# A change to a kernel

A Trainium2 kernel in raw Bass. Each change is traced through the code before it is run; then its result is given, and at the end why.

## The inputs

From the reference program:

~~~python
kernel_name = 'mk_dlrm_tower_d1_rec_r8_072e66'
~~~

The reference program's inputs, by name, type and shape:

~~~text
dense_ctx: float32 [1024, 16]
ids: int32 [1024, 32]
tbl_0: float32 [125000, 16]
tbl_1: float32 [12500, 16]
tbl_2: float32 [1250, 16]
tbl_3: float32 [1000, 16]
tbl_4: float32 [1250, 16]
tbl_5: float32 [125000, 16]
tbl_6: float32 [12500, 16]
tbl_7: float32 [1250, 16]
tbl_8: float32 [1250, 16]
tbl_9: float32 [1000, 16]
tbl_10: float32 [1250, 16]
tbl_11: float32 [12500, 16]
tbl_12: float32 [125000, 16]
tbl_13: float32 [1250, 16]
tbl_14: float32 [12500, 16]
tbl_15: float32 [12500, 16]
tbl_16: float32 [12500, 16]
tbl_17: float32 [1000, 16]
tbl_18: float32 [1250, 16]
tbl_19: float32 [1250, 16]
tbl_20: float32 [1000, 16]
tbl_21: float32 [1000, 16]
tbl_22: float32 [1250, 16]
tbl_23: float32 [1000, 16]
tbl_24: float32 [12500, 16]
tbl_25: float32 [125000, 16]
tbl_26: float32 [1000, 16]
tbl_27: float32 [12500, 16]
tbl_28: float32 [1000, 16]
tbl_29: float32 [1000, 16]
tbl_30: float32 [1000, 16]
tbl_31: float32 [12500, 16]
W_top1: float32 [208, 512]
b_top1: float32 [512]
W_top2: float32 [512, 256]
b_top2: float32 [256]
W_top3: float32 [256, 1]
L0_rec_W0: float32 [32, 32, 64]
L0_rec_W1: float32 [32, 64, 64]
L0_rec_W2: float32 [32, 64, 64]
~~~

## The kernel

This version passes the check below. Parts that the changes do not touch are left out, as marked.

~~~python
from contextlib import ExitStack
import concourse.bass as bass
from concourse import mybir
F32 = mybir.dt.float32
I32 = mybir.dt.int32
ALU = mybir.AluOpType
ACT = mybir.ActivationFunctionType
# ... lines 8 to 14 stand in the diff
NAT, SWP = 0, 1
def cin_tower(nc, dense_t, ids, tables, w0, w1, w2, wt1, bt1, wt2, bt2, wt3, out):
    DENSE, B = dense_t.shape
    M, H, K = w0.shape
    D = tables[0].shape[1]
    TILES = B // P
    HALVES = 2
    ND = D // HALVES
    N = ND * P
    NH = N // 2
    ROW = D * P
    CH = M // 4
    PAIRS = CH // 2
    CH0 = (M // 2) * M // P
    PAIRS0 = CH0 // 2
    EXTRA = P // (M // 2)
    NE = N // EXTRA
    F1 = wt1.shape[1]
# ... lines 33 to 38 stand in the diff
    def pool_pairs(b):
        return (3,) if b == 0 else (0, 1, 2)
    def l1_phases(b):
        return (NAT, SWP) if b == 0 else (SWP, NAT)
    def l1_dve(b):
        return [(v, j) for v in l1_phases(b) for j in range(PAIRS) if not (v == NAT and j in pool_pairs(b))]
    def l2_dve():
        return [(v, j) for v in (NAT, SWP) for j in range(PAIRS)]
    def l1_order(b):
        if b == 0:
            return [(NAT, 0), (NAT, 1), (NAT, 2), (SWP, 0), (SWP, 1), (SWP, 2), (NAT, 3), (SWP, 3)]
        return [(NAT, 0), (NAT, 1), (SWP, 0), (NAT, 2), (SWP, 1), (SWP, 2), (SWP, 3), (NAT, 3)]
    z_before = {}
    count = 0
    for i in range(PAIRS0):
        z_before[0, 0, i] = count
# ... lines 55 to 66 left out
    zp_before = {}
# ... lines 68 to 72 left out
    def l1_phase_end(b, v):
        return max(z_before[1, b, w, j] for w, j in l1_dve(b) if w == v) + 1
    def l0_end(b):
        return z_before[0, b, PAIRS0 - 1] + 1
    def l2_phase_end(b, v):
# ... lines 78 to 89 stand in the diff
        def ps(name, shape):
            return ctx.enter_context(nc.psum_tensor(name, shape, F32))
        def sem(name):
            return ctx.enter_context(nc.semaphore(name))
        x0t = nc.dram_tensor("x0t", [TILES * 2 * M, ROW], F32, kind="Internal")
        w0h = nc.dram_tensor("w0h", [M * 2 * H, K], F32, kind="Internal")
        w0m = nc.dram_tensor("w0m", [2 * M * H, K], F32, kind="Internal")
        x0b = [sb(f"x0b_{s}", [P, CH, N]) for s in range(HALVES)]
        x0_rep = sb("x0_rep", [P, N])
        x0_rot = sb("x0_rot", [P, CH0, N])
        x0_lo = sb("x0_lo", [P, NE])
        x0_hi = sb("x0_hi", [P, NE])
        z_dve = sb("z_dve", [P, Z_SLOTS, 2, N])
# ... lines 103 to 109 stand in the diff
        w_symb = z_pool[:, 0, 0, 0:CH0 * K].rearrange("p (c k) -> p c k", k=K)
        diag_scale = sb("diag_scale", [P, 1])
        extra_mask = sb("extra_mask", [P, EXTRA])
        w_ex = sb("w_ex", [P, K])
        w_exb = sb("w_exb", [P, K])
# ... lines 115 to 117 left out
        wt1_in = [z_pool[0:wt1_rows[i], 1, i, 0:F1] for i in range(2)]
        wt2_in = z_pool[:, 2, 0, 0:JC1 * F2].rearrange("p (c j) -> p c j", j=F2)
        wt1_s = [sb(f"wt1_{i}", [wt1_rows[i], JC1, P]) for i in range(2)]
        wt2_s = sb("wt2_s", [P, JC1, JC2, P])
        wt3_s = sb("wt3_s", [P, JC2])
# ... lines 123 to 129 stand in the diff
        h2 = sb("h2", [P, JC2, P])
        y_row = sb("y_row", [1, P])
        acc = [ps(f"acc{i}", [P, NH]) for i in range(3)]
        xq = [ps(f"xq{i}", [P, N]) for i in range(2)]
        psm = ps("psm", [P, 512])
        ids_in = sem("ids_in")
        dense_in = sem("dense_in")
# ... lines 137 to 142 left out
        x0b_in = [[sem(f"x0b_in_{s}_{half}") for half in range(2)] for s in range(HALVES)]
        rep_in = sem("rep_in")
        rot_in = [sem(f"rot_in_{i}") for i in range(PAIRS0)]
        ext_in = sem("ext_in")
        x0t0_written = [sem(f"x0t0_written_{g}") for g in range(GRP)]
        x0t_written = sem("x0t_written")
        out_written = sem("out_written")
# ... lines 150 to 156 stand in the diff
        mask_ready = sem("mask_ready")
        w_summed = sem("w_summed")
        w_ready = sem("w_ready")
        z_made = sem("z_made")
        z_used = sem("z_used")
        zp_made = sem("zp_made")
        zp_used = sem("zp_used")
        ze_made = sem("ze_made")
        ze_used = sem("ze_used")
        x1_ready = [sem("x1_nat_ready"), sem("x1_swp_ready")]
        x2_ready = [sem("x2_nat_ready"), sem("x2_swp_ready")]
        rep_ready = sem("rep_ready")
        xs_ready = sem("xs_ready")
        zacc_set = [sem(f"zacc{l}_set") for l in range(3)]
        zacc_added = [sem(f"zacc{l}_added") for l in range(3)]
        z_summed = sem("z_summed")
        zsum_ready = sem("zsum_ready")
        h1_done = sem("h1_done")
        h1_relu = sem("h1_relu")
        h2_done = sem("h2_done")
# ... lines 177 to 236 stand in the diff
                    for r in range(4):
                        sp.dma_start(w_cin[l][Q * r:Q * r + Q, v, :, :],
                                     bass.AP(w.tensor, r * K * K + (r + v) % 2 * Q * K,
                                             [[K, Q], [4 * K * K, CH], [1, K]])).then_inc(w_in, 16)
            load_dense(0)
# ... lines 242 to 283 stand in the diff
                nc.gpsimd.tensor_tensor(z_pool[:, k % ZP_SLOTS, :, :], x0b[b % 2][:, 2 * j:2 * j + 2, :],
                                        xs[:, :].unsqueeze(1).broadcast_to([P, 2, N]), ALU.mult).then_inc(zp_made, 1)
            def extra(b):
                pool.wait_ge(ext_in, 32 * (b + 1))
                if b > 0:
                    pool.wait_ge(ze_used, b)
                nc.gpsimd.tensor_tensor(z_extra[:, :], x0_lo[:, :], x0_hi[:, :], ALU.mult).then_inc(ze_made, 1)
# ... lines 291 to 299 left out
            gather_later(GATHER_FIRST - 6, GATHER_FIRST)
            pool.wait_ge(w_summed, 2)
            pool.wait_ge(mlp_ordered, 3)
            for b in range(BLOCKS):
# ... lines 304 to 343 stand in the diff
            nc.vector.tensor_reduce(extra_mask[:, :], ident[:, :].rearrange("p (m e) -> p e m", e=EXTRA),
                                    AXIS_X, ALU.add).then_inc(mask_ready, 1)
            nc.vector.tensor_tensor(sel[:, :], ident[:, 0:K], ident[:, K:2 * K], ALU.add).then_inc(mask_ready, 1)
            dve.wait_ge(mask_ready, 3)
            nc.vector.tensor_scalar(diag_scale[:, :], diag_scale[:, :], -0.5, 1.0, ALU.mult, ALU.add).then_inc(mask_ready, 1)
            dve.wait_ge(w0_in, (3 + CH0) * 16)
            nc.vector.tensor_tensor(w_ex[:, :], w_ex[:, :], w_exb[:, :], ALU.add).then_inc(w_summed, 1)
            nc.vector.tensor_tensor(w_sym[:, :, :], w_sym[:, :, :], w_symb[:, :, :], ALU.add).then_inc(w_summed, 1)
            dve.wait_ge(w_summed, 2)
            dve.wait_ge(mask_ready, 4)
            nc.vector.tensor_scalar(w_sym[:, 0, :], w_sym[:, 0, :], diag_scale[:, 0:1], None, ALU.mult).then_inc(w_ready, 1)
            nc.vector.tensor_tensor(w_extra[:, :, :], w_ex[:, :].unsqueeze(1).broadcast_to([P, EXTRA, K]),
# ... lines 356 to 377 stand in the diff
                for half in range(2):
                    for side in range(2):
                        ins = nc.scalar.activation(out_tile[K * half:K * half + K, NH * side:NH * side + NH],
                                                   acc[l][K * side:K * side + K, :], ACT.Relu)
                ins.then_inc(ready, 1)
            def spread_swp(out_tile, l, ready):
                for r in range(4):
                    for side in range(2):
                        row = K * side + (r + 1) % 2 * Q
# ... lines 387 to 429 stand in the diff
                                          [[P, P], [P * P, g1 - g0], [1, P]]),
                                  emb_t[:, g0:g1, :]).then_inc(written, 16)
            def move_first_tile(g0, g1):
                for g in range(g0, g1):
                    act.wait_ge(emb_transposed, g + 1)
                    ins = nc.scalar.copy(emb_t[:, g, :], psm[:, P * g:P * g + P])
# ... lines 436 to 451 stand in the diff
                nc.scalar.copy(zsum[1][0:K, :], psm[0:K, P:2 * P]).then_inc(zsum_ready, 1)
            def h1_out(t):
                act.wait_ge(h1_done, t + 1)
                for jc in range(JC1):
                    nc.scalar.activation(h1[:, jc, :], psm[:, P * jc:P * jc + P], ACT.Relu,
                                         bias=bt1_s[:, jc:jc + 1]).then_inc(h1_relu, 1)
            def h2_out(t):
                act.wait_ge(h2_done, t + 1)
                for jc in range(JC2):
                    ins = nc.scalar.activation(h2[:, jc, :], psm[:, P * jc:P * jc + P], ACT.Relu,
                                               bias=bt2_s[:, jc:jc + 1])
# ... lines 463 to 473 stand in the diff
                act.dma_start(bass.AP(w0m, rep0 * M * H * K, [[H * K, M], [1, H * K]]),
                              w0.rearrange("m h k -> m (h k)")).then_inc(w0_copied, 16)
            act.wait_ge(w0_copied, 64)
            act.dma_start(w_ex[:, :], bass.AP(w0h, (M // 2) * K,
                                              [[(2 * H + 1) * K, M // 2], [0, EXTRA], [1, K]])).then_inc(w0_in, 16)
            act.dma_start(w_exb[:, :], bass.AP(w0m, (M // 2) * H * K,
                                               [[(H + 1) * K, M // 2], [0, EXTRA], [1, K]])).then_inc(w0_in, 16)
            act.dma_start(w_sym[:, :, :],
                          bass.AP(w0h, 0, [[(2 * H + 1) * K, M], [CH0 * K, 4], [1, CH0 * K]])).then_inc(w0_in, 16)
# ... lines 483 to 493 left out
            for i in range(2):
                nc.scalar.copy(wt1_s[i][:, :, :],
                               wt1_in[i].rearrange("p (f c) -> p c f", c=JC1)).then_inc(mlp_ordered, 1)
# ... lines 497 to 555 stand in the diff
                        ins = nc.tensor.matmul(acc[l][K * side:K * side + K, :], weights[c],
# ... lines 557 to 618 stand in the diff
                                               start=i == 0, stop=i == 1)
# ... lines 620 to 626 stand in the diff
                                               h1[:, c, :], start=c == 0, stop=c == JC1 - 1)
# ... lines 628 to 634 stand in the diff
                ins.then_inc(y_done, 1)
            def keep_warm(n):
# ... lines 637 to 674 stand in the diff
            mlp3(TILES - 1)
N_TABLES = 32
def kernel(**inputs):
# ... lines 678 to 683 left out
    def dram(name, transposed=False):
        a = _np.ascontiguousarray(_np.asarray(inputs[name]).T if transposed else inputs[name])
        arrays[f"in_{name}_dram"] = a
        return nc.dram_tensor(f"in_{name}_dram", a.shape, _mybir.dt.from_np(a.dtype), kind="ExternalInput").ap()
    tables = [dram(f"tbl_{f}") for f in range(N_TABLES)]
# ... lines 689 to 693 left out
~~~

## The check

Each version is built for the chip and then run in the instruction-level simulator with its race detector on. The run must end, and the outputs must be finite and agree with the reference within bounds. A version can fail by a data race, a semaphore race, a deadlock, NaN or inf, wrong values, a read of memory that it has not written, or a refusal by the build. The simulator fills memory that was never written with NaN and refuses most reads of bytes that still belong to an earlier tile.

## Change 1, to the kernel above

~~~diff
--- before.py
+++ after.py
@@ -8,7 +8,7 @@
 AXIS_X = mybir.AxisListType.X
 P = 128
 Q = 32
-GATHER_FIRST, GATHER_BLOCK = 22, 20
+GATHER_FIRST, GATHER_SECOND, GATHER_BLOCK = 22, 26, 16
 Z_SLOTS = 5
 ZP_SLOTS = 3
 WARM_L0, WARM_FIRST_X = 7, 5
@@ -33,6 +33,7 @@
     F2 = wt2.shape[1]
     JC1, JC2 = F1 // P, F2 // P
     GRP = M * D // P
+    HG, HM, HALF = GRP // 2, M // 2, GRP // 2 * P
     BLOCKS = TILES * HALVES
     LAST = BLOCKS - 1
     assert M == 32 and K == 64 and HALVES == 2
@@ -78,12 +79,15 @@
         return z_before[2, b, v, PAIRS - 1] + 1
     def zp_end(b):
         return zp_before[b, pool_pairs(b)[-1]] + 1
-    ps_steps = [("T", 0)]
-    for b in range(BLOCKS):
-        t = b // 2
-        names = [("Z", t - 1), ("T", t + 1), ("M1", t - 1)] if b % 2 == 0 else [("M2", t - 1), ("M3", t - 1)]
-        ps_steps += [(name, tile) for name, tile in names if 0 <= tile < TILES]
-    ps_steps += [(name, TILES - 1) for name in ("Z", "M1", "M2", "M3")]
+    PER_TILE = z_before[2, 5, NAT, 0] - z_before[2, 3, NAT, 0]
+    ZP_PER_TILE = zp_before[4, 0] - zp_before[2, 0]
+    assert PER_TILE % Z_SLOTS == 0 and ZP_PER_TILE % ZP_SLOTS == 0
+    def blk(t, k):
+        return 2 * t + k if isinstance(t, int) else 2 + k
+    def since(t, per_tile):
+        return 0 if isinstance(t, int) else per_tile * (t - 1)
+    def is_last(t, k):
+        return isinstance(t, int) and 2 * t + k == LAST
     with ExitStack() as ctx:
         def sb(name, shape, dt=F32):
             return ctx.enter_context(nc.sbuf_tensor(name, shape, dt))
@@ -103,7 +107,8 @@
         z_pool = sb("z_pool", [P, ZP_SLOTS, 2, N])
         z_extra = sb("z_extra", [P, NE])
         xs = sb("xs", [P, N])
-        zacc = [[sb(f"zacc{l}_{i}", [P, NH]) for i in range(2)] for l in range(3)]
+        zrelu = [sb(f"zrelu{l}", [P, NH]) for l in range(3)]
+        zacc = [sb(f"zacc{l}", [P, NH]) for l in range(3)]
         zsum = [sb("zsum01", [2 * K, P]), sb("zsum2_dense", [K + DENSE, P])]
         sel = sb("sel", [P, K])
         w_sym = sb("w_sym", [P, CH0, K])
@@ -123,7 +128,7 @@
         bt1_s = sb("bt1_s", [P, JC1])
         bt2_s = sb("bt2_s", [P, JC2])
         ids_all = sb("ids_all", [P, TILES, M], I32)
-        emb = [sb(f"emb{i}", [P, M * D]) for i in range(2)]
+        emb = sb("emb", [P, M * D])
         emb_t = sb("emb_t", [P, GRP, P])
         ident = sb("ident", [P, P])
         h1 = sb("h1", [P, JC1, P])
@@ -150,7 +155,7 @@
         ident_zeroed = sem("ident_zeroed")
         ident_ready = sem("ident_ready")
         gathered0 = [sem(f"gathered0_{g}") for g in range(GRP)]
-        gathered = [sem(f"gathered_{i}") for i in range(2)]
+        gathered = [sem(f"gathered_half{i}") for i in range(2)]
         emb_transposed = sem("emb_transposed")
         emb0_copied = sem("emb0_copied")
         emb_copied = sem("emb_copied")
@@ -177,60 +182,71 @@
         h2_relu = sem("h2_relu")
         y_done = sem("y_done")
         y_copied = sem("y_copied")
-        def x0b_ready(b, j):
-            s, half = b % 2, j // 2
+        def x0b_ready(t, s, j):
             first = 2 * 4 * 16 if s == 0 else 4 * 16
-            return x0b_in[s][half], first + 4 * 16 * (b // 2)
-        def bank(phase):
-            return xq[phase % 2]
-        def acc_done(l, b):
+            return x0b_in[s][j // 2], 4 * 16 * t + first
+        def bank(k, i):
+            return xq[(k + i) % 2]
+        def l1_made(t, k, v):
+            return z_made, l1_phase_end(blk(t, k), v) + since(t, PER_TILE)
+        def l0_made(t, k):
+            return z_made, l0_end(blk(t, k)) + since(t, PER_TILE)
+        def l2_made(t, k, v):
+            return z_made, l2_phase_end(blk(t, k), v) + since(t, PER_TILE)
+        def pool_made(t, k):
+            return zp_made, zp_end(blk(t, k)) + since(t, ZP_PER_TILE)
+        def acc_done(l, t, k):
             if l == 0:
-                return ze_used, b + 1
+                return ze_used, 2 * t + k + 1
+            b = blk(t, k)
             if l == 1:
                 v, j = l1_order(b)[-1]
-                return z_used, z_before[1, b, v, j] + 1
-            return z_used, l2_phase_end(b, SWP)
-        def ps_step_read(i):
-            name, t = ps_steps[i]
-            if name == "T":
-                return (emb0_copied, GRP) if t == 0 else (emb_copied, t)
-            if name == "Z":
-                return zsum_ready, t + 1
-            if name == "M1":
-                return h1_relu, JC1 * (t + 1)
-            if name == "M2":
-                return h2_relu, t + 1
-            return y_copied, t + 1
+                return z_used, z_before[1, b, v, j] + 1 + since(t, PER_TILE)
+            return z_used, l2_phase_end(b, SWP) + since(t, PER_TILE)
         block = ctx.enter_context(nc.Block())
         @block.sync
         def _(sp):
-            def x0_rows(b, row, dims, col=0):
-                t, s = b // 2, b % 2
-                return bass.AP(x0t, t * (2 * M * ROW) + (row * ROW + s * N + col), dims)
-            def load_x0b(b, c0, c1):
+            def x0_rows(t, s, row, dims):
+                return bass.AP(x0t, t * (2 * M * ROW) + (row * ROW + s * N), dims)
+            def load_x0b(t, s, c0, c1):
                 for r in range(4):
-                    sp.dma_start(x0b[b % 2][Q * r:Q * r + Q, c0:c1, :],
-                                 x0_rows(b, r + 4 * c0, [[0, Q], [4 * ROW, c1 - c0], [1, N]])
-                                 ).then_inc(x0b_in[b % 2][c0 // (CH // 2)], 16)
-            def load_l0(b):
-                sp.dma_start(x0_rep[:, :], x0_rows(b, 0, [[ROW, M], [0, 4], [1, N]])).then_inc(rep_in, 16)
+                    sp.dma_start(x0b[s][Q * r:Q * r + Q, c0:c1, :],
+                                 x0_rows(t, s, r + 4 * c0, [[0, Q], [4 * ROW, c1 - c0], [1, N]])
+                                 ).then_inc(x0b_in[s][c0 // (CH // 2)], 16)
+            def load_l0(t, s):
+                sp.dma_start(x0_rep[:, :], x0_rows(t, s, 0, [[ROW, M], [0, 4], [1, N]])).then_inc(rep_in, 16)
                 for c in range(CH0):
-                    sp.dma_start(x0_rot[:, c, :], x0_rows(b, c, [[ROW, M], [CH0 * ROW, 4], [1, N]])
+                    sp.dma_start(x0_rot[:, c, :], x0_rows(t, s, c, [[ROW, M], [CH0 * ROW, 4], [1, N]])
                                  ).then_inc(rot_in[c // 2], 16)
                 sp.dma_start(x0_lo[:, :],
-                             x0_rows(b, 0, [[ROW, M // 2], [NE, EXTRA], [1, NE]])).then_inc(ext_in, 16)
+                             x0_rows(t, s, 0, [[ROW, M // 2], [NE, EXTRA], [1, NE]])).then_inc(ext_in, 16)
                 sp.dma_start(x0_hi[:, :],
-                             x0_rows(b, M // 2, [[ROW, M // 2], [NE, EXTRA], [1, NE]])).then_inc(ext_in, 16)
-            def wait_x0t(t):
-                if t == 0:
-                    for g in range(GRP):
-                        sp.wait_ge(x0t0_written[g], 32)
-                else:
-                    sp.wait_ge(x0t_written, 32 * t)
+                             x0_rows(t, s, M // 2, [[ROW, M // 2], [NE, EXTRA], [1, NE]])).then_inc(ext_in, 16)
             def load_dense(t):
-                if t > 0:
+                sp.dma_start(zsum[1][K:K + DENSE, :],
+                             bass.AP(dense_t.tensor, t * P, [[B, DENSE], [1, P]])).then_inc(dense_in, 16)
+            def body(t):
+                first_tile, last_tile = isinstance(t, int) and t == 0, isinstance(t, int) and t == TILES - 1
+                for k in range(2):
+                    if not is_last(t, k):
+                        if not (first_tile and k == 0):
+                            sp.wait_ge(*l2_made(t, k - 1, SWP))
+                            sp.wait_ge(*pool_made(t, k - 1))
+                        for half in range(2):
+                            load_x0b(t + k, 1 - k, CH // 2 * half, CH // 2 * (half + 1))
+                    if first_tile and k == 0:
+                        sp.wait_ge(*l0_made(0, 0))
+                        sp.wait_ge(ze_made, 1)
+                        load_l0(0, 1)
+                    if not last_tile:
+                        if k == 0:
+                            sp.wait_ge(x0t_written, 64 * (t + 1))
+                        sp.wait_ge(*l0_made(t, k + 1))
+                        sp.wait_ge(ze_made, 2 * t + k + 2)
+                        load_l0(t + 1, k)
+                if not first_tile:
                     sp.wait_ge(h1_done, t)
-                sp.dma_start(zsum[1][K:K + DENSE, :], bass.AP(dense_t.tensor, t * P, [[B, DENSE], [1, P]])).then_inc(dense_in, 16)
+                    load_dense(t)
             sp.dma_start(ids_all[:, :, :], ids.rearrange("(t p) f -> p t f", p=P)).then_inc(ids_in, 16)
             for l, (w, w_in) in enumerate(((w1, w1_in), (w2, w2_in))):
                 for v in (NAT, SWP):
@@ -242,42 +258,28 @@
             for g in range(GRP):
                 sp.wait_ge(x0t0_written[g], 32)
                 if g == GRP - 1:
-                    load_l0(0)
-                load_x0b(0, 2 * g, 2 * g + 2)
-            for b in range(BLOCKS):
-                if b < LAST:
-                    wait_x0t((b + 1) // 2)
-                    if b > 0:
-                        sp.wait_ge(z_made, l2_phase_end(b - 1, SWP))
-                        sp.wait_ge(zp_made, zp_end(b - 1))
-                    load_x0b(b + 1, 0, CH // 2)
-                    load_x0b(b + 1, CH // 2, CH)
-                if b == 0:
-                    sp.wait_ge(z_made, l0_end(0))
-                    sp.wait_ge(ze_made, 1)
-                    load_l0(1)
-                if b < LAST - 1:
-                    wait_x0t((b + 2) // 2)
-                    sp.wait_ge(z_made, l0_end(b + 1))
-                    sp.wait_ge(ze_made, b + 2)
-                    load_l0(b + 2)
-                if b % 2 == 1 and b > 1:
-                    load_dense(b // 2)
+                    load_l0(0, 0)
+                load_x0b(0, 0, 2 * g, 2 * g + 2)
+            body(0)
+            with sp.Fori(1, TILES - 2) as t:
+                body(t)
+            body(TILES - 2)
+            body(TILES - 1)
             sp.wait_ge(out_written, 16 * TILES)
         @block.gpsimd
         def _(pool):
             def gather(t, f, done):
                 nc.gpsimd.indirect_dma_start(
-                    out=emb[t % 2][:, D * f:D * f + D], out_offset=None, in_=tables[f],
+                    out=emb[:, D * f:D * f + D], out_offset=None, in_=tables[f],
                     in_offset=bass.IndirectOffsetOnAxis(ap=ids_all[:, t, f:f + 1], axis=0)).then_inc(done, 16)
             def gather_later(i0, i1):
                 for i in range(i0, min(i1, (TILES - 1) * M)):
                     t, f = 1 + i // M, i % M
-                    if f == 0 and t > 1:
-                        pool.wait_ge(emb_transposed, GRP * (t - 1))
-                    gather(t, f, gathered[t % 2])
+                    if f % HM == 0:
+                        pool.wait_ge(emb_transposed, GRP * (t - 1) + HG * (f // HM + 1))
+                    gather(t, f, gathered[f // HM])
             def multiply(b, j):
-                pool.wait_ge(*x0b_ready(b, j))
+                pool.wait_ge(*x0b_ready(b // 2, b % 2, j))
                 k = zp_before[b, j]
                 if k >= ZP_SLOTS:
                     pool.wait_ge(zp_used, k + 1 - ZP_SLOTS)
@@ -304,40 +306,60 @@
                 pool.wait_ge(xs_ready, b + 1)
                 for j in pool_pairs(b):
                     multiply(b, j)
-                g = GATHER_FIRST + GATHER_BLOCK * b
-                gather_later(g, g + GATHER_BLOCK // 2)
+                n = GATHER_SECOND if b == 0 else GATHER_BLOCK
+                g = GATHER_FIRST if b == 0 else GATHER_FIRST + GATHER_SECOND + GATHER_BLOCK * (b - 1)
+                gather_later(g, g + n // 2)
                 if b < LAST:
                     extra(b + 1)
-                gather_later(g + GATHER_BLOCK // 2, g + GATHER_BLOCK)
+                gather_later(g + n // 2, g + n)
         @block.vector
         def _(dve):
-            def product(k, in0, in1):
-                if k >= Z_SLOTS:
-                    dve.wait_ge(z_used, k + 1 - Z_SLOTS)
-                nc.vector.tensor_tensor(z_dve[:, k % Z_SLOTS, :, :], in0.unsqueeze(1).broadcast_to([P, 2, N]), in1,
+            def product(base, t, in0, in1):
+                if not isinstance(t, int) or base >= Z_SLOTS:
+                    dve.wait_ge(z_used, base + 1 - Z_SLOTS + since(t, PER_TILE))
+                nc.vector.tensor_tensor(z_dve[:, base % Z_SLOTS, :, :], in0.unsqueeze(1).broadcast_to([P, 2, N]), in1,
                                         ALU.mult).then_inc(z_made, 1)
-            def cin_pair(l, b, v, j, phase):
-                dve.wait_ge(*x0b_ready(b, j))
-                dve.wait_ge((x1_ready if l == 1 else x2_ready)[v], b + 1)
-                product(z_before[l, b, v, j], bank(phase)[:, :], x0b[b % 2][:, 2 * j:2 * j + 2, :])
-            def layer0(b, in0):
+            def cin_pair(l, t, k, v, j, i):
+                dve.wait_ge(*x0b_ready(t, k, j))
+                dve.wait_ge((x1_ready if l == 1 else x2_ready)[v], 2 * t + k + 1)
+                product(z_before[l, blk(t, k), v, j], t, bank(k, i)[:, :], x0b[k][:, 2 * j:2 * j + 2, :])
+            def layer0(t, k, in0):
                 for i in range(PAIRS0):
-                    dve.wait_ge(rot_in[i], 32 * (b + 1))
-                    product(z_before[0, b, i], in0, x0_rot[:, 2 * i:2 * i + 2, :])
-            def add_relu(l, b):
-                t = b // 2
-                dve.wait_ge(*acc_done(l, b))
+                    dve.wait_ge(rot_in[i], 32 * (2 * t + k + 1))
+                    product(z_before[0, blk(t, k), i], t, in0, x0_rot[:, 2 * i:2 * i + 2, :])
+            def add_relu(l, t):
+                dve.wait_ge(*acc_done(l, t, 1))
                 dve.wait_ge(zacc_set[l], t + 1)
                 if l == 0:
-                    dve.wait_ge(xs_ready, b + 1)
-                    dve.wait_ge(x1_ready[NAT], b + 1)
-                    dve.wait_ge(x1_ready[SWP], b + 1)
+                    dve.wait_ge(xs_ready, 2 * t + 2)
+                    dve.wait_ge(x1_ready[NAT], 2 * t + 2)
+                    dve.wait_ge(x1_ready[SWP], 2 * t + 2)
+                    if not (isinstance(t, int) and t == 0):
+                        dve.wait_ge(z_summed, t)
                 if l == 1:
-                    dve.wait_ge(x2_ready[NAT], b + 1)
-                    dve.wait_ge(x2_ready[SWP], b + 1)
-                z = zacc[l][t % 2]
-                nc.vector.scalar_tensor_tensor(z[:, :], acc[l][:, :], 0.0, z[:, :], ALU.max,
+                    dve.wait_ge(x2_ready[NAT], 2 * t + 2)
+                    dve.wait_ge(x2_ready[SWP], 2 * t + 2)
+                nc.vector.scalar_tensor_tensor(zacc[l][:, :], acc[l][:, :], 0.0, zrelu[l][:, :], ALU.max,
                                                ALU.add).then_inc(zacc_added[l], 1)
+            def body(t):
+                first_tile = isinstance(t, int) and t == 0
+                for k in range(2):
+                    for i, (v, j) in enumerate(l1_dve(blk(t, k))):
+                        cin_pair(1, t, k, v, j, l1_phases(blk(t, k)).index(v))
+                        if k == 0 and i == 1 and first_tile is False:
+                            dve.wait_ge(z_used, l2_phase_end(blk(t, -1), SWP) + since(t, PER_TILE))
+                            dve.wait_ge(zacc_set[2], t)
+                            nc.vector.scalar_tensor_tensor(zacc[2][:, :], acc[2][:, :], 0.0, zrelu[2][:, :], ALU.max,
+                                                           ALU.add).then_inc(zacc_added[2], 1)
+                        if k == 1 and i == 4:
+                            add_relu(0, t)
+                    if not is_last(t, k):
+                        dve.wait_ge(rep_ready, 2 * t + k + 1)
+                        layer0(t, k + 1, bank(k, 2)[:, :])
+                    for i, (v, j) in enumerate(l2_dve()):
+                        cin_pair(2, t, k, v, j, 3 + v)
+                        if k == 1 and i == 4:
+                            add_relu(1, t)
             dve.wait_ge(ident_ready, 1)
             nc.vector.tensor_reduce(diag_scale[:, :], ident[:, :].rearrange("p (m q) -> p m q", q=4)[:, :, 0],
                                     AXIS_X, ALU.add).then_inc(mask_ready, 1)
@@ -356,22 +378,13 @@
                                     extra_mask[:, :].unsqueeze(2).broadcast_to([P, EXTRA, K]),
                                     ALU.mult).then_inc(w_ready, 1)
             dve.wait_ge(rep_in, 16)
-            layer0(0, x0_rep[:, :])
-            for b in range(BLOCKS):
-                for i, (v, j) in enumerate(l1_dve(b)):
-                    cin_pair(1, b, v, j, 5 * b + l1_phases(b).index(v))
-                    if b > 0 and b % 2 == 0 and i == 1:
-                        add_relu(2, b - 1)
-                    if b % 2 == 1 and i == 4:
-                        add_relu(0, b)
-                if b < LAST:
-                    dve.wait_ge(rep_ready, b + 1)
-                    layer0(b + 1, bank(5 * b + 2)[:, :])
-                for i, (v, j) in enumerate(l2_dve()):
-                    cin_pair(2, b, v, j, 5 * b + 3 + v)
-                    if b % 2 == 1 and i == 4:
-                        add_relu(1, b)
-            add_relu(2, LAST)
+            layer0(0, 0, x0_rep[:, :])
+            body(0)
+            with dve.Fori(1, TILES - 2) as t:
+                body(t)
+            body(TILES - 2)
+            body(TILES - 1)
+            add_relu(2, TILES - 1)
         @block.scalar
         def _(act):
             def spread_nat(out_tile, l, ready):
@@ -387,43 +400,40 @@
                         ins = nc.scalar.activation(out_tile[Q * r:Q * r + Q, NH * side:NH * side + NH],
                                                    acc[l][row:row + Q, :], ACT.Relu)
                 ins.then_inc(ready, 1)
-            def x1_nat(b):
-                act.wait_ge(*acc_done(0, b))
-                if b > 0:
-                    act.wait_ge(z_made, l2_phase_end(b - 1, SWP))
-                spread_nat(bank(5 * b + l1_phases(b).index(NAT)), 0, x1_ready[NAT])
-            def x1_swp(b):
-                act.wait_ge(*acc_done(0, b))
-                if b > 0:
-                    act.wait_ge(z_made, l2_phase_end(b - 1, NAT))
-                spread_swp(bank(5 * b + l1_phases(b).index(SWP)), 0, x1_ready[SWP])
-            def x1_pool(b):
-                act.wait_ge(*acc_done(0, b))
-                if b > 0:
-                    act.wait_ge(zp_made, zp_end(b - 1))
+            def x1_nat(t, k):
+                act.wait_ge(*acc_done(0, t, k))
+                if blk(t, k) > 0:
+                    act.wait_ge(*l2_made(t, k - 1, SWP))
+                spread_nat(bank(k, l1_phases(blk(t, k)).index(NAT)), 0, x1_ready[NAT])
+            def x1_swp(t, k):
+                act.wait_ge(*acc_done(0, t, k))
+                if blk(t, k) > 0:
+                    act.wait_ge(*l2_made(t, k - 1, NAT))
+                spread_swp(bank(k, l1_phases(blk(t, k)).index(SWP)), 0, x1_ready[SWP])
+            def x1_pool(t, k):
+                act.wait_ge(*acc_done(0, t, k))
+                if blk(t, k) > 0:
+                    act.wait_ge(*pool_made(t, k - 1))
                 spread_nat(xs, 0, xs_ready)
-            def x2_nat(b):
-                act.wait_ge(*acc_done(1, b))
-                act.wait_ge(z_made, l1_phase_end(b, l1_phases(b)[1]))
-                spread_nat(bank(5 * b + 3), 1, x2_ready[NAT])
-            def x2_swp(b):
-                act.wait_ge(*acc_done(1, b))
-                if b < LAST:
-                    act.wait_ge(z_made, l0_end(b + 1))
-                spread_swp(bank(5 * b + 4), 1, x2_ready[SWP])
-            def rep(b):
-                act.wait_ge(rep_in, 16 * (b + 1))
-                act.wait_ge(z_made, l1_phase_end(b - 1, l1_phases(b - 1)[0]))
+            def x2_nat(t, k):
+                act.wait_ge(*acc_done(1, t, k))
+                act.wait_ge(*l1_made(t, k, l1_phases(blk(t, k))[1]))
+                spread_nat(bank(k, 3), 1, x2_ready[NAT])
+            def x2_swp(t, k):
+                act.wait_ge(*acc_done(1, t, k))
+                if not is_last(t, k):
+                    act.wait_ge(*l0_made(t, k + 1))
+                spread_swp(bank(k, 4), 1, x2_ready[SWP])
+            def rep(t, k):
+                act.wait_ge(rep_in, 16 * (2 * t + k + 1))
+                act.wait_ge(*l1_made(t, k - 1, l1_phases(blk(t, k - 1))[0]))
                 for side in range(2):
-                    ins = nc.scalar.copy(bank(5 * (b - 1) + 2)[:, NH * side:NH * side + NH],
+                    ins = nc.scalar.copy(bank(k - 1, 2)[:, NH * side:NH * side + NH],
                                          x0_rep[:, NH * side:NH * side + NH])
                 ins.then_inc(rep_ready, 1)
-            def set_relu(l, b):
-                t = b // 2
-                act.wait_ge(*acc_done(l, b))
-                if t > 1:
-                    act.wait_ge(z_summed, t - 1)
-                nc.scalar.activation(zacc[l][t % 2][:, :], acc[l][:, :], ACT.Relu).then_inc(zacc_set[l], 1)
+            def set_relu(l, t, k):
+                act.wait_ge(*acc_done(l, t, k))
+                nc.scalar.activation(zrelu[l][:, :], acc[l][:, :], ACT.Relu).then_inc(zacc_set[l], 1)
             def write_x0t(t, g0, g1, written):
                 for rep_ in range(2):
                     act.dma_start(bass.AP(x0t, t * (2 * M * ROW) + (rep_ * M * ROW + g0 * P * P),
@@ -436,16 +446,18 @@
                     ins.then_inc(emb0_copied, 1)
                     act.wait_ge(emb0_copied, g + 1)
                     write_x0t(0, g, g + 1, x0t0_written[g])
-            def move_tile(t):
-                if t == 1:
-                    for g in range(GRP):
-                        act.wait_ge(x0t0_written[g], 32)
-                else:
-                    act.wait_ge(x0t_written, 32 * (t - 1))
-                act.wait_ge(emb_transposed, GRP * (t + 1))
-                nc.scalar.copy(emb_t[:, :, :], psm[:, :].rearrange("p (g b) -> p g b", g=GRP)).then_inc(emb_copied, 1)
-                act.wait_ge(emb_copied, t)
-                write_x0t(t, 0, GRP, x0t_written)
+            def move_half(t, h):
+                if h == 0:
+                    if isinstance(t, int) and t == 1:
+                        for g in range(GRP):
+                            act.wait_ge(x0t0_written[g], 32)
+                    else:
+                        act.wait_ge(x0t_written, 64 * (t - 1))
+                act.wait_ge(emb_transposed, GRP * t + HG * (h + 1))
+                nc.scalar.copy(emb_t[:, HG * h:HG * h + HG, :],
+                               psm[:, HALF:2 * HALF].rearrange("p (g b) -> p g b", g=HG)).then_inc(emb_copied, 1)
+                act.wait_ge(emb_copied, 2 * (t - 1) + h + 1)
+                write_x0t(t, HG * h, HG * h + HG, x0t_written)
             def zsum_out(t):
                 act.wait_ge(z_summed, t + 1)
                 nc.scalar.copy(zsum[0][:, :], psm[:, 0:P])
@@ -463,11 +475,48 @@
                 ins.then_inc(h2_relu, 1)
             def y_out(t):
                 act.wait_ge(y_done, t + 1)
-                if t > 0:
+                if not (isinstance(t, int) and t == 0):
                     act.wait_ge(out_written, 16 * t)
                 nc.scalar.copy(y_row[0:1, :], psm[0:1, 0:P]).then_inc(y_copied, 1)
                 act.wait_ge(y_copied, t + 1)
                 act.dma_start(bass.AP(out.tensor, t * P, [[P, 1], [1, P]]), y_row[0:1, :]).then_inc(out_written, 16)
+            def body(t):
+                first_tile, last_tile = isinstance(t, int) and t == 0, isinstance(t, int) and t == TILES - 1
+                more = not isinstance(t, int) or t + 2 < TILES
+                for k in range(2):
+                    last = is_last(t, k)
+                    if k == 0 and first_tile:
+                        move_half(1, 0)
+                    elif k == 0 and not last_tile:
+                        move_half(t + 1, 1)
+                    x2_nat(t, k)
+                    x2_swp(t, k)
+                    if not last:
+                        x1_pool(t, k + 1)
+                    if k == 0:
+                        if not first_tile:
+                            zsum_out(t - 1)
+                        set_relu(1, t, 0)
+                    elif not first_tile:
+                        h2_out(t - 1)
+                    if not last:
+                        x1_swp(t, k + 1)
+                        if k == 1:
+                            set_relu(0, t, 2)
+                    if k == 0 and first_tile:
+                        move_half(1, 1)
+                    if k == 1 and more:
+                        move_half(t + 2, 0)
+                    if k == 1 and not first_tile:
+                        y_out(t - 1)
+                    if not last:
+                        x1_nat(t, k + 1)
+                    if k == 0:
+                        set_relu(2, t, 0)
+                        if not first_tile:
+                            h1_out(t - 1)
+                    if not last_tile:
+                        rep(t, k + 2)
             for rep0 in range(2):
                 act.dma_start(bass.AP(w0h, rep0 * H * K, [[2 * H * K, M], [1, H * K]]),
                               w0.rearrange("m h k -> m (h k)")).then_inc(w0_copied, 16)
@@ -497,59 +546,36 @@
             nc.scalar.copy(wt2_s[:, :, :, :],
                            wt2_in.rearrange("p c (f j) -> p c j f", j=JC2)).then_inc(mlp_ordered, 1)
             move_first_tile(1, GRP)
-            x1_nat(0)
-            x1_swp(0)
-            x1_pool(0)
-            set_relu(0, 0)
-            rep(1)
-            for b in range(BLOCKS):
-                t, even = b // 2, b % 2 == 0
-                x2_nat(b)
-                x2_swp(b)
-                if b < LAST:
-                    x1_pool(b + 1)
-                if even:
-                    if t > 0:
-                        zsum_out(t - 1)
-                    set_relu(1, b)
-                    if t < TILES - 1:
-                        move_tile(t + 1)
-                elif t > 0:
-                    h2_out(t - 1)
-                if b < LAST:
-                    x1_swp(b + 1)
-                    if not even:
-                        set_relu(0, b + 1)
-                if not even and t > 0:
-                    y_out(t - 1)
-                if b < LAST:
-                    x1_nat(b + 1)
-                if even:
-                    set_relu(2, b)
-                    if t > 0:
-                        h1_out(t - 1)
-                if b < LAST - 1:
-                    rep(b + 2)
+            x1_nat(0, 0)
+            x1_swp(0, 0)
+            x1_pool(0, 0)
+            set_relu(0, 0, 0)
+            rep(0, 1)
+            body(0)
+            with act.Fori(1, TILES - 2) as t:
+                body(t)
+            body(TILES - 2)
+            body(TILES - 1)
             zsum_out(TILES - 1)
             h1_out(TILES - 1)
             h2_out(TILES - 1)
             y_out(TILES - 1)
         @block.tensor
         def _(pe):
-            def claim(l, b):
-                if b == 0:
+            def claim(l, t, k):
+                if blk(t, k) == 0:
                     return
                 if l == 0:
-                    pe.wait_ge(xs_ready, b)
-                    pe.wait_ge(x1_ready[NAT], b)
-                    pe.wait_ge(x1_ready[SWP], b)
+                    pe.wait_ge(xs_ready, 2 * t + k)
+                    pe.wait_ge(x1_ready[NAT], 2 * t + k)
+                    pe.wait_ge(x1_ready[SWP], 2 * t + k)
                 if l == 1:
-                    pe.wait_ge(x2_ready[NAT], b)
-                    pe.wait_ge(x2_ready[SWP], b)
-                if (b - 1) % 2 == 0:
-                    pe.wait_ge(zacc_set[l], (b - 1) // 2 + 1)
+                    pe.wait_ge(x2_ready[NAT], 2 * t + k)
+                    pe.wait_ge(x2_ready[SWP], 2 * t + k)
+                if k == 1:
+                    pe.wait_ge(zacc_set[l], t + 1)
                 else:
-                    pe.wait_ge(zacc_added[l], (b - 1) // 2 + 1)
+                    pe.wait_ge(zacc_added[l], t + k // 2)
             def pair(l, z, weights, start, stop):
                 for c in range(2):
                     for side in range(2):
@@ -557,62 +583,63 @@
                                                z[:, c, NH * side:NH * side + NH],
                                                start=start and c == 0, stop=stop and c == 1)
                 return ins
-            def layer0(b):
-                claim(0, b)
+            def layer0(t, k):
+                claim(0, t, k)
                 for i in range(PAIRS0):
-                    k = z_before[0, b, i]
-                    pe.wait_ge(z_made, k + 1)
-                    pair(0, z_dve[:, k % Z_SLOTS, :, :], [w_sym[:, 2 * i + c, :] for c in range(2)],
+                    n = z_before[0, blk(t, k), i]
+                    pe.wait_ge(z_made, n + 1 + since(t, PER_TILE))
+                    pair(0, z_dve[:, n % Z_SLOTS, :, :], [w_sym[:, 2 * i + c, :] for c in range(2)],
                          i == 0, False).then_inc(z_used, 1)
-                pe.wait_ge(ze_made, b + 1)
+                pe.wait_ge(ze_made, 2 * t + k + 1)
                 for e in range(EXTRA // 2):
                     for side in range(2):
                         ins = nc.tensor.matmul(acc[0][K * side:K * side + K, NE * e:NE * e + NE],
                                                w_extra[:, EXTRA // 2 * side + e, :], z_extra[:, :],
                                                start=False, stop=e == EXTRA // 2 - 1)
                 ins.then_inc(ze_used, 1)
-            def cin_pair(l, b, v, j, i):
+            def cin_pair(l, t, k, v, j, i):
                 weights = [w_cin[l - 1][:, v, 2 * j + c, :] for c in range(2)]
+                b = blk(t, k)
                 if l == 1 and v == NAT and j in pool_pairs(b):
-                    k = zp_before[b, j]
-                    pe.wait_ge(zp_made, k + 1)
-                    pair(l, z_pool[:, k % ZP_SLOTS, :, :], weights, i == 0, i == 2 * PAIRS - 1).then_inc(zp_used, 1)
+                    n = zp_before[b, j]
+                    pe.wait_ge(zp_made, n + 1 + since(t, ZP_PER_TILE))
+                    pair(l, z_pool[:, n % ZP_SLOTS, :, :], weights, i == 0, i == 2 * PAIRS - 1).then_inc(zp_used, 1)
                 else:
-                    k = z_before[l, b, v, j]
-                    pe.wait_ge(z_made, k + 1)
-                    pair(l, z_dve[:, k % Z_SLOTS, :, :], weights, i == 0, i == 2 * PAIRS - 1).then_inc(z_used, 1)
-            def claim_ps(name, t):
-                pe.wait_ge(*ps_step_read(ps_steps.index((name, t)) - 1))
+                    n = z_before[l, b, v, j]
+                    pe.wait_ge(z_made, n + 1 + since(t, PER_TILE))
+                    pair(l, z_dve[:, n % Z_SLOTS, :, :], weights, i == 0, i == 2 * PAIRS - 1).then_inc(z_used, 1)
             def transpose_first():
                 for g in range(GRP):
                     pe.wait_ge(gathered0[g], 16 * M // GRP)
                     if g > 0:
                         pe.wait_ge(emb0_copied, g)
-                    nc.tensor.transpose(psm[:, P * g:P * g + P], emb[0][:, P * g:P * g + P],
+                    nc.tensor.transpose(psm[:, P * g:P * g + P], emb[:, P * g:P * g + P],
                                         ident[:, :]).then_inc(emb_transposed, 1)
-            def transpose_tile(t):
-                pe.wait_ge(gathered[t % 2], 16 * M * ((t + 1) // 2))
-                claim_ps("T", t)
-                for g in range(GRP):
-                    nc.tensor.transpose(psm[:, P * g:P * g + P], emb[t % 2][:, P * g:P * g + P],
+            def transpose_half(t, h):
+                pe.wait_ge(gathered[h], 16 * HM * t)
+                if isinstance(t, int) and t == 1 and h == 0:
+                    pe.wait_ge(emb0_copied, GRP)
+                else:
+                    pe.wait_ge(emb_copied, 2 * (t - 1) + h)
+                for g in range(HG):
+                    c = P * (HG * h + g)
+                    nc.tensor.transpose(psm[:, HALF + P * g:HALF + P * g + P], emb[:, c:c + P],
                                         ident[:, :]).then_inc(emb_transposed, 1)
             def sum_d(t):
                 for l in range(3):
                     pe.wait_ge(zacc_added[l], t + 1)
-                claim_ps("Z", t)
                 last = ND // 2 - 1
                 for d in range(ND // 2):
                     for l in range(2):
-                        nc.tensor.matmul(psm[K * l:K * l + K, 0:P], sel[:, :], zacc[l][t % 2][:, P * d:P * d + P],
+                        nc.tensor.matmul(psm[K * l:K * l + K, 0:P], sel[:, :], zacc[l][:, P * d:P * d + P],
                                          start=d == 0, stop=d == last)
                 for d in range(ND // 2):
-                    ins = nc.tensor.matmul(psm[0:K, P:2 * P], sel[:, :], zacc[2][t % 2][:, P * d:P * d + P],
+                    ins = nc.tensor.matmul(psm[0:K, P:2 * P], sel[:, :], zacc[2][:, P * d:P * d + P],
                                            start=d == 0, stop=d == last)
                 ins.then_inc(z_summed, 1)
             def mlp1(t):
                 pe.wait_ge(zsum_ready, t + 1)
                 pe.wait_ge(dense_in, 16 * (t + 1))
-                claim_ps("M1", t)
                 for jc in range(JC1):
                     for i in range(2):
                         ins = nc.tensor.matmul(psm[:, P * jc:P * jc + P], wt1_s[i][:, jc, :], zsum[i][:, :],
@@ -620,7 +647,6 @@
                 ins.then_inc(h1_done, 1)
             def mlp2(t):
                 pe.wait_ge(h1_relu, JC1 * (t + 1))
-                claim_ps("M2", t)
                 for jc in range(JC2):
                     for c in range(JC1):
                         ins = nc.tensor.matmul(psm[:, P * jc:P * jc + P], wt2_s[:, c, jc, :],
@@ -628,7 +654,6 @@
                 ins.then_inc(h2_done, 1)
             def mlp3(t):
                 pe.wait_ge(h2_relu, t + 1)
-                claim_ps("M3", t)
                 for c in range(JC2):
                     ins = nc.tensor.matmul(psm[0:1, 0:P], wt3_s[:, c:c + 1], h2[:, c, :],
                                            start=c == 0, stop=c == JC2 - 1)
@@ -637,38 +662,58 @@
                 for _i in range(n):
                     nc.tensor.matmul(psm[:, :], ident[:, :], emb_t[:, :, :].rearrange("p g b -> p (g b)"),
                                      start=True, stop=True)
+            def body(t):
+                first_tile, last_tile = isinstance(t, int) and t == 0, isinstance(t, int) and t == TILES - 1
+                more = not isinstance(t, int) or t + 2 < TILES
+                for k in range(2):
+                    claim(1, t, k)
+                    for i, (v, j) in enumerate(l1_order(blk(t, k))):
+                        cin_pair(1, t, k, v, j, i)
+                        if k == 0 and i == 2:
+                            if first_tile:
+                                transpose_half(1, 0)
+                            elif not last_tile:
+                                transpose_half(t + 1, 1)
+                    if not is_last(t, k):
+                        layer0(t, k + 1)
+                    if not first_tile:
+                        if k == 0:
+                            sum_d(t - 1)
+                        else:
+                            mlp2(t - 1)
+                    claim(2, t, k)
+                    for i, (v, j) in enumerate(l2_dve()):
+                        cin_pair(2, t, k, v, j, i)
+                        if i == 2 and k == 0 and first_tile:
+                            transpose_half(1, 1)
+                        if i == 2 and k == 1 and more:
+                            transpose_half(t + 2, 0)
+                        if i == 4 and k == 1 and not first_tile:
+                            mlp3(t - 1)
+                    if not first_tile:
+                        if k == 0:
+                            if not last_tile:
+                                pe.wait_ge(emb_copied, 2 * (t + 1))
+                            mlp1(t - 1)
+                        else:
+                            pe.wait_ge(y_copied, t)
             pe.wait_ge(ident_ready, 1)
             transpose_first()
             pe.wait_ge(emb0_copied, GRP)
             pe.wait_ge(x0t0_written[GRP - 1], 32)
             keep_warm(WARM_L0)
             pe.wait_ge(w_ready, 2)
-            layer0(0)
+            layer0(0, 0)
             keep_warm(WARM_FIRST_X)
             pe.wait_ge(w1_in, 8 * 16)
             pe.wait_ge(w2_in, 8 * 16)
             pe.wait_ge(mlp_in, 6 * 16)
             pe.wait_ge(mlp_ordered, 3)
-            for b in range(BLOCKS):
-                t, even = b // 2, b % 2 == 0
-                claim(1, b)
-                for i, (v, j) in enumerate(l1_order(b)):
-                    cin_pair(1, b, v, j, i)
-                if b < LAST:
-                    layer0(b + 1)
-                if even and t > 0:
-                    sum_d(t - 1)
-                if not even and t > 0:
-                    mlp2(t - 1)
-                claim(2, b)
-                for i, (v, j) in enumerate(l2_dve()):
-                    cin_pair(2, b, v, j, i)
-                    if even and i == 1 and t < TILES - 1:
-                        transpose_tile(t + 1)
-                    if not even and i == 4 and t > 0:
-                        mlp3(t - 1)
-                if even and t > 0:
-                    mlp1(t - 1)
+            body(0)
+            with pe.Fori(1, TILES - 2) as t:
+                body(t)
+            body(TILES - 2)
+            body(TILES - 1)
             sum_d(TILES - 1)
             mlp1(TILES - 1)
             mlp2(TILES - 1)
~~~

### Trace

1. The diff, in order:
 - Gather constants become 22/26/16. `HG, HM, HALF` are new, and `ps_steps` goes. `PER_TILE`, `ZP_PER_TILE`, `blk`, `since` and `is_last` appear.
 - SBUF: `zacc` pairs become one `zrelu` and one `zacc` per layer; `emb` becomes a single buffer; `gathered` is now per half.
 - `x0b_ready`, `bank` and `acc_done` are re-indexed; `ps_step_read` goes.
 - SP, DVE, ACT and PE get `body(t)` under `Fori(1, TILES - 2)`. Pool gathers per half.
 - ACT: `move_tile` becomes `move_half`, reading `psm[:, HALF:2*HALF]`; `x0t_written` now counts 64 per tile.
 - PE: `transpose_tile` becomes `transpose_half`; every `claim_ps` goes. `mlp1` gains an `emb_copied` wait before it, and `y_copied` is waited at the end of k=1.

2. Shapes. M=32 and K=64 are asserted. `psm` is [P, 512] and `transpose_first` fills it in GRP pieces of 128, which fits GRP=4 and D=16. So HG=2, HM=16, HALF=256, ND=8, N=1024, CH=8, PAIRS=4, CH0=4, PAIRS0=2. `psm` is 2 KiB per partition, exactly one bank. `acc[i]` is one bank each.

3. Does the loop arithmetic match the unrolled counts? DVE makes 5 + 2 + 8 = 15 products per block past block 0 and before the last, so PER_TILE=30 and 30 % 5 = 0. Pool makes 3 per block, 6 per tile, and 6 % 3 = 0. At t=1, `blk`=2+k and `since`=0; at t=2, `since`=30. The slot `base % Z_SLOTS` therefore stays the same. For k=-1 the base is block 1, and blocks 1 to 3 also advance by 30. `bank(5b+i)` had parity b+i, which equals `(k+i) % 2`. All agree.

4. `x0b_ready`: s=0 gives 128 + 64t (eight DMAs per half for tile 0, four later), and s=1 gives 64 + 64t, as before. SP loads x0b[1] in k=0 and x0b[0] of t+1 in k=1, after `l2_made(t, k-1, SWP)` and `pool_made(t, k-1)`, which cover both readers. This closes.

5. Can a gather overwrite the single `emb` early? Tile 1 f=0 waits `emb_transposed` 2 and f=16 waits 4. Tile 2 f=0 waits 6, reached by `transpose_half(1, 0)`. PE waits `gathered[h]` at 256t, and the next tile's increments to that semaphore come only after those transposes. No mixed increments remain.

6. Do the gathers deadlock? Block 0 issues up to index 47, passing f=0 of tile 2 on `transpose_half(1, 0)` in layer 1 of block 0. Block 1 issues 48 to 63, needing 8 transposes, which come in layer 2 of block 0. Block 2 issues 64 to 79, needing 10, from block 1. Each wait points at earlier PE work. Total capacity 48 + 16(2·TILES − 1) exceeds 32(TILES − 1). Pool's setup lines 291-299 are partly unseen; the printed waits form no cycle.

7. `x0t_written`: each half adds 2 × 16 = 32. SP waits 64(t+1), and `move_half(t+2, 0)` waits 64(t+1) before issuing more. No semaphore race. `emb_copied` counts run 1, 2, 3, and `transpose_half(t, h)` waits 2(t−1)+h, so consecutive transposes follow the previous copy.

8. `zrelu`/`zacc` reuse. ACT's `set_relu(0, t, 2)` waits for layer 0 of block 2t+2, and PE `claim(0, t, 2)` waited `zacc_added[0]` t+1, so DVE has read `zrelu[0]`. Layers 1 and 2 follow the same chain. DVE writes `zacc[0]` after `z_summed` ≥ t, and `zacc[1]` and `zacc[2]` come later in its queue. For t=0 nothing was read yet. This closes.

9. `psm` is now unguarded except for named waits. Is every ACT read ordered against every PE write to that bank? Previously each PE step waited for the previous step's ACT read through `claim_ps`. Take body t=1, k=1. PE issues `mlp2(0)`, then `claim(2, 1, 1)`, which waits only `zacc_set[2]` ≥ 2, then pairs i=0, 1, 2 and `transpose_half(3, 0)` into columns 256-511. That transpose waits `gathered[0]` and `emb_copied` 2(3−1)+0 = 4, set by `move_half(2, 1)` in k=0.

10. ACT in k=1 runs `x2_nat`, `x2_swp`, `x1_pool(1, 2)`, then `h2_out(0)`, which waits `h2_done` 1 and reads `psm[:, P*jc:...]` from column 0, then increments `h2_relu`. Does PE wait for `h2_relu` before the transpose? Only `mlp3` does, at i == 4, two pairs later. Could the pairs imply it? They need `z_made` for NAT 0..2, so DVE needs `x2_ready[NAT]` and the bank, both from `x2_nat`, ahead of `h2_out`. Slot reuse needs only `z_used`, from PE itself. `x1_pool` may hold ACT back on `pool_made`, making `h2_out` later still. Nothing orders the h2 read against the transpose write.

11. Are disjoint columns enough? `wt2_in` needs JC1·F2 ≤ 1024, so the bytes can be disjoint (with F2 ≤ 256). The Trainium skill's PSUM page says a TensorE write and a ScalarE read on one bank × quadrant collide even at disjoint columns, and that guarding must go by bank. Both accesses span the same partitions. `transpose_first`, its waits unchanged, waits `emb0_copied` g between disjoint 128-column pieces, and `add_relu(0, ...)` waits `xs_ready` and `x1_ready` merely to separate reads of an `acc` bank; those waits fit that rule.

12. Other `psm` pairs. In k=0, `sum_d(t-1)` writes columns 0-255 while ACT's `move_half(t+1, 1)` reads 256-511. `sum_d` waits only `zacc_added[l]` ≥ t, and layer 0 before it depends on work ahead of that copy, so this is unordered too, though several pairs separate the two in time. In k=1, `move_half(t+2, 0)` reads while `mlp3(t-1)` writes partition 0; `mlp3` waits `h2_relu` alone. `mlp1` is covered by `emb_copied` 2(t+1), and the next body's `sum_d` by `y_copied`.

13. has_written: no transpose falls inside an open `psm` group, and the two `sum_d` groups sit in different quadrants. Values therefore stand, apart from a collision.

14. Weighing: the loop counts, buffer reuse and semaphores hold. The removed bank-wide chain leaves three PE-write/ACT-read pairs on the one `psm` bank unordered, the h2 read against `transpose_half(t + 2, 0)` being the closest in time. The forecast is a PSUM bank race, with some doubt over whether the detector judges disjoint columns by bank.

Verdict before the run: it fails with a data race (chance of passing: 33 in 100).

### Result

The version failed with a data race.

~~~text
PsumBankConflict: PSUM bank conflict (core 0): PE WRITE(psm) and the earlier Activation READ(psm) both use PSUM bank 7, partitions 0-31, and nothing orders them: the earlier instruction is Activation instruction #124 and engine PE is only synchronized with Activation instructions through #123.
Prior Instruction I-2184 : ACT TensorCopy wait:S[emb_transposed]>=R[Activation_tmp_2181] out=[dt.float32@emb_t_set+256:[[512, 128], [1, 256]]] in=[dt.float32@psm_set+256:[[512, 128], [1, 256]]]  update:S[emb_copied]++1
Current Instruction I-2968 :  PE Matmult wait:S[zacc2_added]>=R[PE_PE___fori_2854_i_snap_2857] out=[dt.float32@psm_set:[[512, 64], [1, 128]]] in=[dt.float32@zacc0_set:[[512, 128], [1, 128]], dt.float32@sel_set:[[64, 128], [1, 64]]] start_tensor_calc=True stop_tensor_calc=False tile_size=(128, 64) tile_position=(0, 0) 
~~~

## Trying a fix

Step 12 found it: the message's Activation #124 is `move_half` at h=1, reading `psm` at offset 256; the PE Matmult is `sum_d`, whose last wait is `zacc2_added`. Its copy wait must precede `sum_d`; steps 10 and 12 name two sibling pairs needing waits.

~~~diff
--- before.py
+++ after.py
@@ -679,4 +679,6 @@
                     if not first_tile:
                         if k == 0:
+                            if not last_tile:
+                                pe.wait_ge(emb_copied, 2 * (t + 1))
                             sum_d(t - 1)
                         else:
@@ -688,11 +690,13 @@
                             transpose_half(1, 1)
                         if i == 2 and k == 1 and more:
+                            if not first_tile:
+                                pe.wait_ge(h2_relu, t)
                             transpose_half(t + 2, 0)
                         if i == 4 and k == 1 and not first_tile:
+                            if more:
+                                pe.wait_ge(emb_copied, 2 * t + 3)
                             mlp3(t - 1)
                     if not first_tile:
                         if k == 0:
-                            if not last_tile:
-                                pe.wait_ge(emb_copied, 2 * (t + 1))
                             mlp1(t - 1)
                         else:
~~~

Every PE write to `psm` now follows the previous ACT read, in both bodies and tail. The risk is a deadlock: `h2_out` needs only PE work before layer 2, and `move_half(t + 2, 0)` needs the NAT products and the transpose at i == 2, all reached before `mlp3`. Counts 2t+2 and 2t+3 match the copies. A fault hidden behind the first one remains possible. Chance of passing: 86 in 100.

The patched version passed the check.

The run confirms that the patched version passes with the `emb_copied` wait ahead of `sum_d`; it was not run on a chip. The patch cures the reported fault. The wait before `mlp1` moved rather than multiplied, since PE reaches `mlp1` only after `sum_d`. The `h2_relu` and `2 * t + 3` waits follow from the code, but no run tested either alone. What is given up is PE running ahead of those ACT reads; the looped body, the single `emb` and the half-tile moves stay.

## Why change 1 failed

The deciding rule is the Trainium skill's PSUM page: a TensorE write and a ScalarE read conflict by bank and 32-partition quadrant, even at disjoint columns. Before the change, `claim_ps("Z", t)` made `sum_d` wait for the ACT read of the preceding step on `psm`.

On a chip the results can be wrong when the two overlap: the page reports `PSUM_COLLISION` and wrong read data. Whether they overlap in time here is not run.

The trace in hindsight. Step 12 decided it: "`sum_d` waits only `zacc_added[l]` ≥ t, and layer 0 before it depends on work ahead of that copy". Step 13 passes over `sum_d`'s third group, layer 2 in columns 128-255, which starts only after the layer 0 group on its quadrants has ended. The ranking in 14 put the h2 read first, yet `sum_d` at k=0 precedes it in every loop body, and it is the pair reported.

The other two pairs never showed in a run of their own; the patched version guards them by `pe.wait_ge(h2_relu, t)` before the transpose and `pe.wait_ge(emb_copied, 2 * t + 3)` before `mlp3`. The doubt over disjoint columns is settled: column 256 onward against 0-127 was refused by bank. Step 6 leans partly on left-out Pool lines, and F2 in step 11 is assumed.

To carry over. When a chain of waits around one shared PSUM bank is replaced by individual waits, or its users are reordered, check that each access to a bank and quadrant is ordered against every access that another engine makes to it, reads against reads included, whatever columns they use.
